# A change to a kernel

A Trainium2 kernel in raw Bass. Each change is traced through the code before it is run; then its result is given, and at the end why.

## The inputs

From the reference program:

~~~python
kernel_name = 'mk_metaformer_d4_conv_nchw384_r4_38385e'
~~~

The reference program's inputs, by name, type and shape:

~~~text
x: float32 [16, 96, 16, 16]
L0_conv_w_large: float32 [96, 1, 13, 13]
L0_conv_w_small: float32 [96, 1, 3, 3]
L0_conv_g_l: float32 [96]
L0_conv_b_l: float32 [96]
L0_conv_m_l: float32 [96]
L0_conv_v_l: float32 [96]
L0_conv_g_s: float32 [96]
L0_conv_b_s: float32 [96]
L0_conv_m_s: float32 [96]
L0_conv_v_s: float32 [96]
L0_conv_g_i: float32 [96]
L0_conv_b_i: float32 [96]
L0_conv_m_i: float32 [96]
L0_conv_v_i: float32 [96]
L0_ffn_gate_w: float32 [96, 4]
L0_ffn_gate_b: float32 [4]
L0_ffn_w1: float32 [4, 96, 384]
L0_ffn_b1: float32 [4, 384]
L0_ffn_w2: float32 [4, 384, 96]
L0_ffn_b2: float32 [4, 96]
L1_conv_Wq: float32 [96, 24]
L1_conv_q_scale: float32 [96]
L1_conv_q_bias: float32 [96]
L1_conv_Wk: float32 [96, 96]
L1_conv_k_scale: float32 [96]
L1_conv_k_bias: float32 [96]
L1_conv_Wv: float32 [192, 96]
L1_conv_v_scale: float32 [192]
L1_conv_v_bias: float32 [192]
L1_conv_Wp: float32 [24, 192]
L1_conv_p_scale: float32 [24]
L1_conv_p_bias: float32 [24]
L1_conv_Wo: float32 [96, 24]
L1_conv_o_scale: float32 [96]
L1_conv_o_bias: float32 [96]
L1_ffn_gate_w: float32 [96, 4]
L1_ffn_gate_b: float32 [4]
L1_ffn_w1: float32 [4, 96, 384]
L1_ffn_b1: float32 [4, 384]
L1_ffn_w2: float32 [4, 384, 96]
L1_ffn_b2: float32 [4, 96]
L2_conv_w_v: float32 [96, 1, 3, 3]
L2_conv_b_v: float32 [96]
L2_conv_w_q: float32 [96, 1, 3, 3]
L2_conv_b_q: float32 [96]
L2_conv_w_k: float32 [96, 1, 3, 3]
L2_conv_b_k: float32 [96]
L2_conv_w_off1: float32 [96, 1, 3, 3]
L2_conv_b_off1: float32 [96]
L2_conv_ln_g: float32 [96]
L2_conv_ln_b: float32 [96]
L2_conv_w_off2: float32 [2, 96]
L2_conv_w_out: float32 [96, 96]
L2_ffn_gate_w: float32 [96, 4]
L2_ffn_gate_b: float32 [4]
L2_ffn_w1: float32 [4, 96, 384]
L2_ffn_b1: float32 [4, 384]
L2_ffn_w2: float32 [4, 384, 96]
L2_ffn_b2: float32 [4, 96]
L3_conv_wq_dw: float32 [96, 1, 3, 3]
L3_conv_wq_bn_g: float32 [96]
L3_conv_wq_bn_b: float32 [96]
L3_conv_wq_bn_m: float32 [96]
L3_conv_wq_bn_v: float32 [96]
L3_conv_wq_pw: float32 [128, 96]
L3_conv_wkv_dw: float32 [96, 1, 3, 3]
L3_conv_wkv_bn_g: float32 [96]
L3_conv_wkv_bn_b: float32 [96]
L3_conv_wkv_bn_m: float32 [96]
L3_conv_wkv_bn_v: float32 [96]
L3_conv_wkv_pw: float32 [256, 96]
L3_conv_wo: float32 [96, 128]
L3_conv_bo: float32 [96]
L3_ffn_W1: float32 [384, 96]
L3_ffn_b1: float32 [384]
L3_ffn_W2: float32 [96, 384]
L3_ffn_b2: float32 [96]
~~~

## The kernel

This version passes the check below. Parts that the changes do not touch are left out, as marked.

~~~python
from contextlib import ExitStack
import numpy as np
import concourse.bass as bass
from concourse import mybir
F32 = mybir.dt.float32
F32R = mybir.dt.float32r
ALU = mybir.AluOpType
ACT = mybir.ActivationFunctionType
AX = mybir.AxisListType
P = 128
C = 96
CB = C + 1
NI = 16
SIDE = 16
PIX = SIDE * SIDE
NT = NI * PIX // P
HALF = C // 2
KL, KS = 13, 3
GC = P // SIDE
NG = C // GC
NE, HID = 4, 4 * C
KC = HID // P
GT = 4
GW = GT * P
# ... lines 25 to 30 stand in the diff
    if isinstance(count, int) and count <= 0:
        return
    eng.wait_ge(sem, count)
class Chain:
    def __init__(self, eng, sem, start=0):
        self.eng, self.sem, self.start, self.n = eng, sem, start, 0
    def sync(self, ins):
        ins.then_inc(self.sem, 1)
        self.n += 1
        self.eng.wait_ge(self.sem, self.start + self.n)
def layernorm_stats(dve, chain, tiles, stats, mean, var, eps, rows=P):
    n = len(tiles)
    for j, tile in enumerate(tiles):
        last = dve.bn_stats(stats[0:rows, j, :], tile)
# ... lines 45 to 52 left out
def layernorm_apply(dve, chain, tiles, outs, stats, mean, rstd, rows=P):
    n = len(tiles)
    s = stats[0:rows, 0:n, :]
    chain.sync(dve.tensor_tensor(mean[0:rows, 0:n], s[:, :, 1], s[:, :, 4], ALU.add))
    chain.sync(dve.tensor_scalar(mean[0:rows, 0:n], mean[0:rows, 0:n], 0.5, None, ALU.mult))
    for j, (tile, out) in enumerate(zip(tiles, outs)):
        last = dve.tensor_scalar(out, tile, mean[0:rows, j:j + 1], rstd[0:rows, j:j + 1],
                                 ALU.subtract, ALU.mult)
    return last
# ... lines 62 to 64 left out
    def sb(self, name, shape, dtype=F32):
        return self.ctx.enter_context(self.nc.sbuf_tensor(f"{self.tag}_{name}", shape, dtype))
# ... lines 67 to 73 left out
def load_weights(sp, T, A):
    def moe_weights(n):
        for t, name in zip(T["moe"][n], ("w1", "w2", "gw", "b2")):
            sp.dma_start(t[tuple(slice(None) for _ in t.shape)], A[f"{name}_{n}"]).then_inc(T["moe_in"][n], 16)
    moe_weights(0)
    for name in LATE:
# ... lines 80 to 82 left out
        else:
            sp.dma_start(t[tuple(slice(None) for _ in t.shape)], A[name]).then_inc(T["late_in"], 16)
    moe_weights(1)
    moe_weights(2)
class WeightWork:
    def __init__(self, s, T, bank):
        self.T, self.bank = T, bank
        self.w1, self.w2 = T["l3_w1"], T["l3_w2"]
        self.w2f = self.w2[:, :, :].rearrange("p k c -> p (k c)")
        self.ones = s.sb("ones", [P, P])
# ... lines 93 to 98 left out
        return self.w2[:, k, 0:QG * (C // QG)].rearrange("p (g r) -> p g r", g=QG)
    def dve_sums(self, dve, chain):
        T, rs, mu = self.T, self.rs, self.mu
        dve.memset(self.ones[:, :], 1.0)
        dve.memset(rs[:, :, :], 0.0)
# ... lines 104 to 110 stand in the diff
        g1 = self.w1[0:C, 0:QG * (HID // QG)].rearrange("c (g r) -> c g r", g=QG)
        dve.tensor_reduce(rs[0:C, 0, :], g1, AX.X, ALU.add)
        for k in range(KC):
            chain.sync(dve.tensor_reduce(mu[:, 0, :], self.w2_groups(k), AX.X, ALU.add))
            chain.sync(dve.tensor_tensor(rs[:, 1, :], rs[:, 1, :], mu[:, 0, :], ALU.add))
# ... lines 116 to 145 left out
def l0_conv(nc, T, A):
    with ExitStack() as ctx:
        s = Scope(nc, ctx, "l0c")
        x0 = s.sb("x0", [P, NT, C])
        xn = s.sb("xn", [P, 2, C, SIDE])
# ... lines 151 to 161 left out
        stats = s.sb("stats", [P, NT, 6])
        mean = s.sb("mean", [P, NT])
        var = s.sb("var", [P, NT])
        rstd = s.sb("rstd", [P, NT])
# ... lines 166 to 175 left out
        dve_step, band_done, full_done, xn_done = (s.sem(n) for n in
# ... lines 177 to 181 left out
        FG = 3
# ... lines 183 to 185 left out
        def _(sp):
# ... lines 187 to 189 left out
            sp.dma_start(T["ident"][:, :], A["ident"]).then_inc(ident_in, 16)
# ... lines 191 to 193 left out
            for k in range(2):
                chans = slice(k * HALF, (k + 1) * HALF)
                sp.wait_ge(back_out, (k + 1) * NG // 2)
                rows = [T["scratch"][h * (NI // 2) * PIX:(h + 1) * (NI // 2) * PIX, chans] for h in range(2)]
# ... lines 198 to 200 left out
                for h in range(2):
                    sp.wait_ge(stored[k][h], 16)
                    sp.dma_start(backB[:, h * NT // 2:(h + 1) * NT // 2, chans],
                                 rows[h].rearrange("(t p) c -> p t c", p=P)).then_inc(reread[k][h], 16)
        @block.gpsimd
        def _(pool):
# ... lines 207 to 211 left out
            for h in range(2):
                half = slice(h * SIDE, (h + 1) * SIDE)
                pool.wait_ge(ln_var, h + 1)
                pool.tensor_tensor(rstd[:, half], var[:, half], mhalf[:, 0:SIDE], ALU.pow).then_inc(ln_rstd, 1)
        @block.scalar
        def _(act):
# ... lines 218 to 222 left out
            def fill(chunk):
                groups = slice(chunk * FG, (chunk + 1) * FG)
                rows = slice(chunk * FG * KL, (chunk + 1) * FG * KL)
# ... lines 226 to 231 left out
            for g2 in range(NG // 2):
                act.wait_ge(turned, g2 + 1)
                act.activation(xt[:, 2 * g2:2 * g2 + 2, :, :].rearrange("p g i r -> p (g i r)"), tp[g2 % 2][:, :],
                               ACT.Copy).then_inc(xt_done, 1)
            act.wait_ge(band_done, 2)
            fill(1)
            for g in range(NG):
# ... lines 239 to 241 left out
                act.activation(conv[:, g % 2, :], cp[g % 2][:, 0:PIX], ACT.Identity,
                               bias=shift[:, 0, g:g + 1]).then_inc(conv_out, 1)
# ... lines 244 to 247 left out
        def _(dve):
# ... lines 249 to 280 left out
            for h, half in enumerate(halves):
                dve.wait_ge(ln_rstd, h + 1)
                layernorm_apply(dve, chain, tiles[half], [xn[:, h, :, t] for t in range(SIDE)],
                                stats[:, half, :], mean[:, half], rstd[:, half]).then_inc(xn_done, 1)
# ... lines 285 to 303 left out
        def _(pe):
            ident = T["ident"]
            pe.wait_ge(ident_in, 16)
            pe.wait_ge(xn_done, 2)
# ... lines 308 to 343 left out
def moe(nc, T, A, layer):
    w1, w2, gw, b2 = T["moe"][layer]
    X, ident = T["X"], T["ident"]
    STEPS = NT // GT
    UPS = 4
    with ExitStack() as ctx:
# ... lines 350 to 352 left out
        xn = s.sb("xn", [P, GT, C])
        xt = s.sb("xt", [CB, 2, GW])
        xh = s.sb("xh", [CB, 2, GW], F32R)
        xl = s.sb("xl", [CB, 2, GW], F32R)
        hid = s.sb("hid", [P, NE * KC, GW])
        stats = s.sb("stats", [P, GT, 6])
        mean = s.sb("mean", [P, GT])
        var = s.sb("var", [P, GT])
        rstd = s.sb("rstd", [P, GT])
# ... lines 362 to 376 left out
        (consts, var_done, rstd_done, logit_done, exp_done, dve_step, xn_done, turned, xt_done, xl_done, w_high,
         w_low, gates_in, gates_read, up_done, hid_done, down_done, added) = (s.sem(n) for n in names)
# ... lines 379 to 388 left out
        def _(pool):
            pool.memset(mhalf[:, :], -0.5)
            pool.memset(euler[:, :], float(np.e)).then_inc(consts, 1)
            pool.wait_ge(consts, 1)
            pool.memset(xt[C:CB, :, :], 1.0).then_inc(consts, 1)
            pool.wait_ge(consts, 2)
            def rstd_of(g):
                pool.wait_ge(var_done, g + 1)
                pool.tensor_tensor(rstd[:, :], var[:, :], mhalf[:, :], ALU.pow).then_inc(rstd_done, 1)
# ... lines 398 to 405 left out
        def _(dve):
            STATS, APPLY, GATES = 4, 2, 15
            EACH = STATS + APPLY + GATES + 2 * NE
            def stats_of(g, chain):
                layernorm_stats(dve, chain, [X[:, GT * g + j, :] for j in range(GT)], stats, mean, var, 1e-5)
                dve.sem_inc(var_done, 1)
            def apply_of(g, chain):
                wait(dve, rstd_done, g + 1)
                wait(dve, turned, g)
                layernorm_apply(dve, chain, [X[:, GT * g + j, :] for j in range(GT)],
                                [xn[:, j, :] for j in range(GT)], stats, mean, rstd).then_inc(xn_done, 1)
# ... lines 417 to 485 left out
            for e in range(NE):
                dve.wait_ge(w_high, e + 1)
                dve.tensor_tensor(expert(w1l, e), expert(w1, e), expert(w1h, e).bitcast(F32), ALU.subtract
                                  ).then_inc(w_low, 1)
# ... lines 490 to 492 left out
            base = chain.n
            steps(dve, step)
        @block.scalar
        def _(act):
# ... lines 497 to 503 left out
            def turned_out(g, p):
                wait(act, turned, g + 1)
                act.activation(xh[0:C, p, :], tp[0:C, :], ACT.Copy)
                act.activation(xt[0:C, p, :], tp[0:C, :], ACT.Copy).then_inc(xt_done, 1)
            act.wait_ge(T["moe_in"][layer], 64)
            act.wait_ge(consts, 2)
            act.activation(xh[C:CB, :, :], xt[C:CB, :, :], ACT.Copy)
            act.activation(xl[C:CB, :, :], xt[C:CB, :, :], ACT.Copy, scale=0.0)
            act.activation(expert(w1h, 0), expert(w1, 0), ACT.Copy).then_inc(w_high, 1)
            turned_out(0, 0)
            for e in range(1, NE):
                act.activation(expert(w1h, e), expert(w1, e), ACT.Copy).then_inc(w_high, 1)
# ... lines 516 to 526 left out
        def _(pe):
            def turn(g):
                wait(pe, xn_done, g + 1)
# ... lines 530 to 540 left out
            def ups(g, p, e):
                if e == 0:
                    wait(pe, xl_done, g + 1)
                for k in range(KC):
                    n = e * KC + k
                    wait(pe, hid_done, NE * KC * g + n - UPS + 1)
                    bank = up[n % UPS][:, :]
                    pe.matmul(bank, w1h[:, n, :], xh[:, p, :], start=True, stop=False)
                    pe.matmul(bank, w1l[:, n, :], xh[:, p, :], start=False, stop=False)
                    pe.matmul(bank, w1h[:, n, :], xl[:, p, :], start=False, stop=True).then_inc(up_done, 1)
# ... lines 551 to 559 left out
            def step(g, p, last):
                for e in range(1, NE):
                    if isinstance(g, int) and g == 0:
                        wait(pe, w_low, e + 1)
# ... lines 564 to 575 left out
            pe.wait_ge(w_low, 1)
            ups(0, 0, 0)
            steps(pe, step)
def l1_attention(nc, T, A):
    X, ident = T["X"], T["ident"]
    H, NB = HEADS, NI
    VW, VWIDE = DH + 1, 2 * DH
    VROW = (H - 1) * VW + VWIDE
    with ExitStack() as ctx:
# ... lines 585 to 592 stand in the diff
        nmax = s.sb("nmax", [P, 2, 2 * H])
        nmh = s.sb("nmh", [2 * H, PIX], F32R)
        nms = s.sb("nms", [P, PIX], F32R)
        pt = s.sb("pt", [P, 2, 2 * PIX])
        rinv = s.sb("rinv", [P, 2 * H])
        ro = s.sb("ro", [P, 2, H * DH])
        rt = s.sb("rt", [C, 2, PIX])
        u = s.sb("u", [DS, PIX])
        y0 = s.sb("y0", [P, 2, 2 * C])
        y1 = s.sb("y1", [P, 2 * C])
        stats = s.sb("stats", [P, 2, 6])
        mean = s.sb("mean", [P, 2])
        var = s.sb("var", [P, 2])
        rstd = s.sb("rstd", [P, 2])
        mhalf = s.sb("mhalf", [P, 2])
        sc_ps = [s.psum(f"sc{i}", [P, 512]) for i in range(2)]
        st_ps = [s.psum(f"st{i}", [P, 512]) for i in range(2)]
# ... lines 610 to 616 stand in the diff
        S = {n: s.sem(n) for n in names}
        block = ctx.enter_context(nc.Block())
        def images(eng, body, tail=1):
            for b in range(3):
                body(b, b % 2)
            with eng.Fori(1, (NB - tail - 1) // 2) as i:
                body(2 * i + 1, 1)
                body(2 * i + 2, 0)
            for b in range(NB - tail, NB):
                body(b, b % 2)
        def is_last(b, n=1):
            return isinstance(b, int) and b >= NB - n
        def operand(kind, b_par, h):
            g, lo = h // 2, KS3 * (h % 2)
            unit, col = (kind, g * PIX) if g < 2 else (2, kind * PIX)
            return qk[lo:lo + KS3, b_par, unit, col:col + PIX]
        @block.gpsimd
        def _(pool):
            pool.memset(mhalf[:, :], -0.5).then_inc(S["consts"], 1)
            pool.wait_ge(S["consts"], 1)
            with pool.Fori(0, NB) as b:
                pool.wait_ge(S["var_done"], b + 1)
# ... lines 639 to 653 stand in the diff
                    wait(dve, S["nm_in"], b)
                dve.tensor_reduce(nmax[:, :, h], sc_ps[h % 2][:, :].rearrange("p (t m) -> p t m", t=2),
                                  AX.X, ALU.max, negate=True).then_inc(S["maxed"], 1)
            def maxima(b):
                wait(dve, S["maxed"], H * (b + 1))
                dve.tensor_scalar(nmax[:, :, H:2 * H], nmax[:, :, 0:H], 1.0, None, ALU.mult
                                  ).then_inc(S["max_done"], 1)
            def maxima_low(b):
                wait(dve, S["nm_high"], b + 1)
                wait(dve, S["st_in"], H * b)
                dve.scalar_tensor_tensor(out=nms[0:2 * H, :], in0=nmh[:, :].bitcast(F32), scalar=low[0:2 * H, 2:3],
                                         in1=m1[0:2 * H, 0:PIX], op0=ALU.mult, op1=ALU.add
                                         ).then_inc(S["nm_done"], 1)
            def unit_low(b, p, n):
# ... lines 668 to 674 stand in the diff
                    last = dve.scalar_tensor_tensor(out=qk[:, p, n, cols], in0=high[:, n, cols].bitcast(F32),
                                                    scalar=low[:, kind:kind + 1], in1=bank[:, cols],
                                                    op0=ALU.mult, op1=ALU.add)
                last.then_inc(S["unit_done"], 1)
            def norm_heads(b, p, chain):
                wait(dve, S["valued"], H * (b + 1))
                wait(dve, S["ht_in"], b)
                o = o_ps[p][:, 0:2 * H * VW].rearrange("p (h d) -> p h d", d=VW)
# ... lines 683 to 690 left out
            def wp_out(b):
                wait(dve, S["wp_in"], b + 1)
                dve.tensor_scalar(u[:, :], m2[0:DS, 0:PIX], sp_[:, 0:1], sp_[:, 1:2], ALU.mult, ALU.add
                                  ).then_inc(S["wp_done"], 1)
            def wo_out(b, p, chain):
                wait(dve, S["wo_in"], b + 1)
                wait(dve, S["x_done"], b + 1)
                chain.sync(dve.tensor_tensor(y1[:, :], m2[:, 0:2 * C], y0[:, p, :], ALU.add))
                x = X[:, bass.ds(2 * b, 2), :].rearrange("p t c -> p (t c)")
                dve.scalar_tensor_tensor(out=x, in0=y1[:, :], scalar=0.0, in1=x, op0=ALU.max, op1=ALU.add
# ... lines 701 to 707 stand in the diff
                else:
                    chain.sync(dve.tensor_scalar(rinv[:, :], rinv[:, :], 1.0, None, ALU.mult))
                if not is_last(b):
                    unit_low(b + 1, 1 - p, 0)
                    unit_low(b + 1, 1 - p, 1)
                if not is_last(b, 2):
                    ln_stats(b + 2, chain)
                if not is_last(b):
# ... lines 716 to 727 left out
                    wo_out(b - 1, 1 - p, chain)
                else:
                    chain.sync(dve.tensor_scalar(rinv[:, :], rinv[:, :], 1.0, None, ALU.mult))
                if not is_last(b):
# ... lines 732 to 744 stand in the diff
                unit_low(0, 0, n)
            ln_stats(1, chain)
            ln_apply(1, chain)
# ... lines 748 to 756 stand in the diff
        @block.scalar
# ... lines 758 to 769 stand in the diff
                act.activation(nmh[:, :], m1[0:2 * H, 0:PIX], ACT.Copy).then_inc(S["nm_high"], 1)
            def values_out(b, p):
                wait(act, S["v_in"], b + 1)
                wait(act, S["valued"], H * (b - 1))
                for m in range(2):
                    last = act.activation(vs[:, p, m, 0:H * VW].rearrange("p (h d) -> p h d", d=VW)[:, :, 0:DH],
                                          m2[:, m * H * DH:(m + 1) * H * DH].rearrange("p (h d) -> p h d", d=DH),
                                          ACT.Copy)
                last.then_inc(S["v_done"], 1)
            def residual_out(b, p):
                wait(act, S["x_in"], b + 1)
                wait(act, S["wo_done"], b - 1)
                act.activation(y0[:, p, :], m1[:, 0:2 * C], ACT.Copy).then_inc(S["x_done"], 1)
            def heads_out(b):
                wait(act, S["ht_in"], b + 1)
                wait(act, S["wp_in"], b)
                act.activation(rt[:, :, :].rearrange("p a n -> p (a n)"), m1[0:C, :], ACT.Copy
                               ).then_inc(S["ht_done"], 1)
            def exps(b, h):
                n = H * b + h
                wait(act, S["st_in"], n + 1)
                wait(act, S["valued"], n - 1)
# ... lines 792 to 799 stand in the diff
                exps(b, 0)
                if not is_last(b):
                    unit_high(b + 1, 1)
                exps(b, 1)
                if not is_last(b):
                    unit_high(b + 1, 2)
                exps(b, 2)
                if not is_last(b):
                    values_out(b + 1, 1 - p)
                if not first:
                    heads_out(b - 1)
                exps(b, 3)
                exps(b, 4)
# ... lines 813 to 824 stand in the diff
            def turn_tokens(b):
                wait(pe, S["xn_done"], b + 1)
# ... lines 827 to 856 stand in the diff
                if h == 0:
                    wait(pe, S["unit_done"], 3 * (b + 1))
                wait(pe, S["maxed"], H * b + h - 1)
                for t in range(2):
# ... lines 861 to 869 left out
            def turned_scores(b, p, h):
                if h == 0:
                    wait(pe, S["nm_done"], b + 1)
                wait(pe, S["exped"], H * b + h - 1)
# ... lines 874 to 878 left out
            def values(b, p, h):
                wait(pe, S["exped"], H * b + h + 1)
# ... lines 881 to 889 left out
            def turn_heads(b):
                wait(pe, S["ro_done"], b + 1)
                wait(pe, S["nm_done"], min(b + 2, NB) if isinstance(b, int) else b + 2)
                wait(pe, S["unit_done"], 3 * min(b + 3, NB) if isinstance(b, int) else 3 * (b + 3))
# ... lines 894 to 899 left out
            def mix_heads(b):
                wait(pe, S["ht_done"], b + 1)
                wait(pe, S["v_done"], min(b + 3, NB) if isinstance(b, int) else b + 3)
                wait(pe, S["wo_done"], b)
                for a in range(2):
                    last = pe.matmul(m2[0:DS, 0:PIX], wp[:, a, :], rt[:, a, :], start=(a == 0), stop=(a == 1))
                last.then_inc(S["wp_in"], 1)
            def mix_out(b):
                wait(pe, S["wp_done"], b + 1)
                for t in range(2):
                    last = pe.matmul(m2[:, t * C:(t + 1) * C], u[:, t * P:(t + 1) * P], wo[:, :], start=True,
                                     stop=True)
# ... lines 912 to 919 stand in the diff
                if not last:
                    unit(b + 1, 0)
                turned_scores(b, p, 0)
                if not last:
# ... lines 924 to 943 left out
                    scores(b + 1, 1 - p, 2)
                    scores(b + 1, 1 - p, 3)
                values(b, p, 3)
                if not first:
# ... lines 948 to 967 stand in the diff
            mix_out(NB - 1)
NH2, HC2 = 12, 32
KSIDE = SIDE // 2
KPIX = KSIDE * KSIDE
# ... lines 972 to 978 left out
def l2_sample(nc, T, A, R):
    X, ident = T["X"], T["ident"]
    Q, K, V = R["Q"], R["K"], R["V"]
    TAPS = KS * KS
    with ExitStack() as ctx:
        s = Scope(nc, ctx, "l2s")
        taps, bias, lnp, woff, ref, coord = (T[f"l2_{n}"] for n in ("taps", "bias", "lnp", "woff", "ref", "coord"))
        diag = s.sb("diag", [P, 3, TAPS, C])
        xn = s.sb("xn", [P, 2, C])
# ... lines 988 to 998 left out
        stats = s.sb("stats", [P, 2, 6])
        mean = s.sb("mean", [P, 2])
        var = s.sb("var", [P, 2])
        rstd = s.sb("rstd", [P, 2])
# ... lines 1003 to 1013 left out
        S = {n: s.sem(n) for n in names}
        block = ctx.enter_context(nc.Block())
        @block.gpsimd
        def _(pool):
# ... lines 1018 to 1020 left out
            pool.memset(mhalf[:, :], -0.5).then_inc(S["consts"], 1)
            pool.wait_ge(S["consts"], 1)
            pool.memset(diag[C:P, :, :, :], 0.0).then_inc(S["consts"], 1)
            pool.wait_ge(S["consts"], 2)
            def tokens_rstd(b):
                wait(pool, S["var_done"], b + 1)
                pool.tensor_tensor(rstd[:, :], var[:, :], mhalf[:, :], ALU.pow).then_inc(S["rstd_done"], 1)
# ... lines 1028 to 1036 left out
        STATS, APPLY, TAPS_A, TAPS_B = 4, 2, 4, 3
        EACH = TAPS_A + STATS + TAPS_B + APPLY
        def images(eng, body):
            body(0, 0, False)
            body(1, 1, False)
            body(2, 0, False)
            with eng.Fori(1, NI // 2 - 1) as i:
                body(2 * i + 1, 1, False)
                body(2 * i + 2, 0, False)
            body(NI - 1, 1, True)
        @block.vector
        def _(dve):
            def ln_stats(b, chain):
                layernorm_stats(dve, chain, [X[:, 2 * b + t, :] for t in range(2)], stats, mean, var, 1e-6)
                dve.sem_inc(S["var_done"], 1)
            def ln_apply(b, chain):
                wait(dve, S["rstd_done"], b + 1)
                wait(dve, S["turned"], b)
                layernorm_apply(dve, chain, [X[:, 2 * b + t, :] for t in range(2)], [xn[:, t, :] for t in range(2)],
                                stats, mean, rstd).then_inc(S["xn_done"], 1)
# ... lines 1057 to 1067 left out
            def body(b, p, last):
# ... lines 1069 to 1093 left out
                dve.tensor_tensor(pos[:, :, :], gp[:, 0:2 * KPIX].rearrange("p (a n) -> p a n", a=2), ref[:, :, :],
                                  ALU.add).then_inc(S["pos_out"], 1)
                assert chain.n == EACH + (0 if last else STATS + APPLY) - 0, chain.n
            dve.wait_ge(S["consts"], 1)
# ... lines 1098 to 1108 left out
        def _(act):
            def tokens_out(b, p):
                wait(act, S["turned"], b + 1)
                wait(act, S["k_in"], b - 1)
                wait(act, S["val_done"], b - 1)
                act.activation(xp[0:C, p, 1:SIDE + 1, 1:SIDE + 1],
                               tp[0:C, 0:PIX].rearrange("c (y x) -> c y x", x=SIDE), ACT.Copy
                               ).then_inc(S["xp_done"], 1)
            def first_tap(b, p):
                wait(act, S["xp_done"], b + 1)
                wait(act, S["vt_in"], b - 1)
                act.activation(val[:, p, :].rearrange("c (y x) -> c y x", x=SIDE), xp[0:C, p, 0:SIDE, 0:SIDE],
                               ACT.Identity, scale=taps[:, 3, 0:1], bias=bias[:, 3:4]).then_inc(S["tap_done"], 1)
            def sampled_out(b):
                wait(act, S["smp_in"], b + 1)
                act.activation(V[:, b, :], sp_[0:C, 0:KPIX], ACT.Copy).then_inc(S["smp_out"], 1)
            def body(b, p, last):
# ... lines 1126 to 1145 left out
                for k, comp in enumerate((0, 1, 1)):
                    ins = act.activation(dist[:, k, :], th[:, comp, :], ACT.Abs, scale=(SIDE - 1) / 2,
                                         bias=coord[:, k:k + 1])
# ... lines 1149 to 1153 left out
            act.wait_ge(S["consts"], 1)
# ... lines 1155 to 1159 left out
        def _(pe):
            def turn(b):
                wait(pe, S["xn_done"], b + 1)
# ... lines 1163 to 1187 left out
            def body(b, p, last):
# ... lines 1189 to 1196 left out
                pe.transpose(fp[:, 0:C], off[:, :], ident[0:C, 0:C]).then_inc(S["on_in"], 1)
# ... lines 1198 to 1202 left out
                pe.transpose(fp[0:C, 0:P], on[:, :], ident[:, :]).then_inc(S["og_in"], 1)
# ... lines 1204 to 1212 left out
            pe.wait_ge(S["consts"], 2)
# ... lines 1214 to 1216 left out
def l2_mix(nc, T, A, R):
    X, ident = T["X"], T["ident"]
    Q, K, V = R["Q"], R["K"], R["V"]
    with ExitStack() as ctx:
# ... lines 1221 to 1237 left out
        S = {n: s.sem(n) for n in names}
        block = ctx.enter_context(nc.Block())
        PARTS = [(g, j) for g in range(N3) for j in range(4)]
        def rows(t, g, j, n):
            return t[HC2 * j:HC2 * (j + 1), :, g, 0:n]
# ... lines 1243 to 1250 left out
        def _(dve):
# ... lines 1252 to 1288 left out
            for n in range(NT // GT):
                dve.wait_ge(S["y_in"], n + 1)
                x = X[:, GT * n:GT * (n + 1), :].rearrange("p t c -> p (t c)")
                dve.tensor_tensor(x, yp[n % 2][:, 0:GT * C], x, ALU.add).then_inc(S["y_out"], 1)
        @block.scalar
        def _(act):
# ... lines 1295 to 1297 left out
            def scores_out(b, p):
                wait(act, S["at_in"], b + 1)
                wait(act, S["o_in"], b - 1)
                act.activation(at[:, p, :], ap_[p][0:HG * KP, 0:N3 * QP], ACT.Copy).then_inc(S["at_out"], 1)
# ... lines 1302 to 1376 left out
TG = GI * PIX // P
QB, Q_EPS = 128.0, 1e-5
def l3_conv(nc, T, A):
    X, ident = T["X"], T["ident"]
    TAPS = KS * KS
    VW = INNER + INNER + C
    with ExitStack() as ctx:
        s = Scope(nc, ctx, "l3c")
        taps, bn, wq, wkv, wvt, wo, bo, mask = (T[f"l3_{n}"] for n in
# ... lines 1386 to 1389 left out
        ones = s.sb("ones", [P, P])
        xn = s.sb("xn", [P, 2, C])
# ... lines 1392 to 1404 left out
        stats = s.sb("stats", [P, 2, 6])
        mean = s.sb("mean", [P, 2])
        var = s.sb("var", [P, 2])
        rstd = s.sb("rstd", [P, 2])
# ... lines 1409 to 1415 left out
        S = {n: s.sem(n) for n in names}
        block = ctx.enter_context(nc.Block())
        def images(eng, body):
            body(0, 0, False)
            body(1, 1, False)
            body(2, 0, False)
            with eng.Fori(1, NI // 2 - 1) as i:
                body(2 * i + 1, 1, False)
                body(2 * i + 2, 0, False)
            body(NI - 1, 1, True)
        @block.gpsimd
        def _(pool):
            pool.memset(xp[:, :, :, :], 0.0)
            pool.memset(ones[:, :], 1.0)
            pool.memset(mhalf[:, :], -0.5).then_inc(S["consts"], 1)
            pool.wait_ge(S["consts"], 1)
            pool.memset(diag[C:P, :, :], 0.0).then_inc(S["consts"], 1)
            pool.wait_ge(S["consts"], 2)
            pool.wait_ge(S["v_eps"], 1)
            pool.tensor_tensor(inv[:, :], shift[:, :], mhalf[0:C, :], ALU.pow).then_inc(S["bn_pow"], 1)
            with pool.Fori(0, NI) as b:
                pool.wait_ge(S["var_done"], b + 1)
                pool.tensor_tensor(rstd[:, :], var[:, :], mhalf[:, :], ALU.pow).then_inc(S["rstd_done"], 1)
                pool.wait_ge(S["xn_done"], b + 1)
# ... lines 1440 to 1442 left out
        LAST = 3
        EACH = LAST + 6 + TAPS - 2
        @block.vector
        def _(dve):
            def ln_stats(b, chain):
                layernorm_stats(dve, chain, [X[:, 2 * b + t, :] for t in range(2)], stats, mean, var, 1e-6)
                dve.sem_inc(S["var_done"], 1)
            def ln_apply(b, chain):
                wait(dve, S["rstd_done"], b + 1)
                wait(dve, S["turned"], b)
                layernorm_apply(dve, chain, [X[:, 2 * b + t, :] for t in range(2)], [xn[:, t, :] for t in range(2)],
                                stats, mean, rstd).then_inc(S["xn_done"], 1)
# ... lines 1455 to 1469 left out
            def body(b, p, last):
# ... lines 1471 to 1516 left out
            base = chain.n
# ... lines 1518 to 1529 left out
        def _(act):
            def tokens_out(b, p):
                wait(act, S["turned"], b + 1)
                wait(act, S["yq_in"], b - 1)
                wait(act, S["ykv_done"], b - 1)
                act.activation(xp[0:C, p, 1:SIDE + 1, 1:SIDE + 1],
                               tp[0:C, 0:PIX].rearrange("c (y x) -> c y x", x=SIDE), ACT.Copy
                               ).then_inc(S["xp_done"], 1)
            def first_tap(b, p):
                wait(act, S["xp_done"], b + 1)
                wait(act, S["kv_in"], b)
                act.activation(ykv[:, :].rearrange("c (y x) -> c y x", x=SIDE), xp[0:C, p, 0:SIDE, 0:SIDE],
                               ACT.Identity, scale=taps[:, 1, 0:1], bias=shift[:, 1:2]).then_inc(S["tap_done"], 1)
            def queries_out(b):
                wait(act, S["yq_in"], b + 1)
                act.activation(yq[:, :], cp[0:C, 0:PIX], ACT.Identity, bias=shift[:, 0:1]).then_inc(S["yq_out"], 1)
                wait(act, S["q_in"], b + 1)
                act.activation(q[:, :], tp[:, 0:PIX], ACT.Copy).then_inc(S["q_out"], 1)
# ... lines 1548 to 1559 left out
            def body(b, p, last):
# ... lines 1561 to 1575 left out
        def _(pe):
            def turn(b):
                wait(pe, S["xn_done"], b + 1)
# ... lines 1579 to 1591 left out
            def queries(b):
                wait(pe, S["yq_out"], b + 1)
                pe.matmul(tp[:, 0:PIX], wq[:, :], yq[:, :], start=True, stop=True).then_inc(S["q_in"], 1)
# ... lines 1595 to 1631 left out
            def body(b, p, last):
# ... lines 1633 to 1649 left out
            pe.wait_ge(S["consts"], 2)
# ... lines 1651 to 1657 left out
            pe.matmul(pp[:, 0:1], ones[:, :], dtot[:, :], start=True, stop=True).then_inc(S["m0_in"], 1)
def l3_ffn(nc, T, A, out):
    X, ident = T["X"], T["ident"]
    TOKS = TG * P
    MS = 2 * KC
    UPS = 3
    with ExitStack() as ctx:
# ... lines 1665 to 1667 left out
        xn = s.sb("xn", [P, TG, C])
# ... lines 1669 to 1675 left out
        stats = s.sb("stats", [P, TG, 6])
        mean = s.sb("mean", [P, TG])
        var = s.sb("var", [P, TG])
        rstd = s.sb("rstd", [P, TG])
# ... lines 1680 to 1687 left out
        S = {n: s.sem(n) for n in names}
# ... lines 1689 to 1699 left out
        def _(pool):
            pool.memset(inv_qb[:, :], 1.0 / QB)
            pool.memset(mhalf[:, :], -0.5).then_inc(S["consts"], 1)
            pool.wait_ge(S["consts"], 1)
            with pool.Fori(0, QG) as g:
                pool.wait_ge(S["var_done"], g + 1)
                pool.tensor_tensor(rstd[:, :], var[:, :], mhalf[:, :], ALU.pow).then_inc(S["rstd_done"], 1)
        @block.vector
        def _(dve):
            def ln(g, chain):
                tiles = [X[:, TG * g + j, :] for j in range(TG)]
                layernorm_stats(dve, chain, tiles, stats, mean, var, 1e-5)
                dve.sem_inc(S["var_done"], 1)
                wait(dve, S["rstd_done"], g + 1)
                wait(dve, S["turned"], g)
                layernorm_apply(dve, chain, tiles, [xn[:, j, :] for j in range(TG)], stats, mean, rstd
                                ).then_inc(S["xn_done"], 1)
# ... lines 1717 to 1777 left out
        def _(act):
            def tokens_out(g):
                wait(act, S["turned"], g + 1)
                wait(act, S["up_in"], MS * g)
                act.activation(xt[0:C, 0:512], tp[0][0:C, :], ACT.Copy)
                act.activation(xt[0:C, 512:TOKS], tp[1][0:C, 0:TB], ACT.Copy).then_inc(S["xt_done"], 1)
# ... lines 1784 to 1801 left out
        def _(pe):
# ... lines 1803 to 1811 left out
            def turn(g):
                wait(pe, S["xn_done"], g + 1)
# ... lines 1814 to 1834 left out
            pe.wait_ge(S["consts"], 1)
# ... lines 1836 to 1849 left out
def build(nc, A, out, phases=PHASES, load_x=False):
    with ExitStack() as ctx:
        s = Scope(nc, ctx, "all")
        T = {"X": s.sb("X", [P, NT, C]), "ident": s.sb("ident", [P, P])}
        T["scratch"] = nc.dram_tensor("conv_scratch", [NT * P, C], F32).ap()
        T["moe"] = [(s.sb(f"w1_{n}", [CB, NE * KC, P]), s.sb(f"w2_{n}", [P, NE * KC, C]),
                     s.sb(f"gw_{n}", [CB, NE]), s.sb(f"b2_{n}", [P, NE, C])) for n in range(3)]
        for name in LATE:
            shape = list(A[name].shape)
# ... lines 1859 to 1861 left out
        if load_x:
            ld = s.sem("ld")
            with nc.Block() as block:
                @block.sync
                def _(sp):
                    sp.dma_start(T["ident"][:, :], A["ident"]).then_inc(ld, 16)
# ... lines 1868 to 1890 left out
        before = nc.snapshot_sems()
# ... lines 1892 to 1918 left out
def layouts(v):
# ... lines 1920 to 1922 left out
    A = {"x_tokens": tokens(x), "ident": np.eye(P, dtype=f)}
# ... lines 1924 to 1929 left out
        for xi in range(SIDE):
# ... lines 1931 to 1942 left out
    for n in range(3):
# ... lines 1944 to 1948 left out
        A[f"gw_{n}"] = np.concatenate([g("gate_w"), g("gate_b").reshape(1, -1)])
        A[f"b2_{n}"] = np.ascontiguousarray(np.broadcast_to(g("b2")[None], (P, NE, C)))
    def stacked(w):
        w = w.reshape(w.shape[:-1] + (SG, 2, 1, KD))
        out = np.zeros(w.shape[:-4] + (SG, 2, KS3 // KD, KD), f)
# ... lines 1954 to 1982 stand in the diff
    A["l2_taps"] = np.stack([c[f"w_{k}"].reshape(C, KS * KS) for k in kinds], axis=1)
    A["l2_bias"] = np.stack([c[f"b_{k}"] for k in kinds], axis=1)
    A["l2_lnp"] = np.stack([c["ln_g"], c["ln_b"]], axis=1)
    A["l2_woff"] = np.repeat(c["w_off2"][::-1].T[:, :, None], P, axis=2)
    line = (np.linspace(0.5, KSIDE - 0.5, KSIDE) / KSIDE * 2 - 1).astype(f)
    ref = np.stack([np.tile(line, KSIDE), np.repeat(line, KSIDE)])
    A["l2_ref"] = np.broadcast_to(ref[None], (P, 2, KPIX))
    px, py = np.arange(P) % SIDE, np.arange(P) // SIDE
# ... lines 1991 to 2010 left out
    A = {name: nc.dram_tensor(name, a.shape, F32, kind="ExternalInput").ap() for name, a in arrays.items()}
# ... lines 2012 to 2015 left out
~~~

## The check

Each version is built for the chip and then run in the instruction-level simulator with its race detector on. The run must end, and the outputs must be finite and agree with the reference within bounds. A version can fail by a data race, a semaphore race, a deadlock, NaN or inf, wrong values, a read of memory that it has not written, or a refusal by the build. The simulator fills memory that was never written with NaN and refuses most reads of bytes that still belong to an earlier tile.

## Change 1, to the kernel above

~~~diff
--- before.py
+++ after.py
@@ -25,6 +25,7 @@
 HEADS, KD, DH = 6, 16, 32
 DS = C // 4
 SG = HEADS // 2
+CT = C + DS
 KS3 = 4 * KD
 BN_EPS = 1e-5
 def wait(eng, sem, count):
@@ -104,7 +105,7 @@
         chain.sync(dve.memset(self.sg[:, :, :], 0.0))
         dve.wait_ge(T["late_in"], 16 * len(LATE))
         wqk, wv, wx, wo = T["l1_wqk"], T["l1_wv"], T["l1_wx"], T["l1_wo"]
-        dve.tensor_tensor(wqk[0:C, :, :, :], wqk[0:C, :, :, :], T["l1_sqk"][:, :, :, :], ALU.mult)
+        dve.tensor_tensor(wqk[:, :, :, :], wqk[:, :, :, :], T["l1_sqk"][:, :, :, :], ALU.mult)
         dve.tensor_tensor(wv[0:C, :], wv[0:C, :], T["l1_sv"][:, :], ALU.mult)
         dve.tensor_tensor(wx[0:C, :], wx[0:C, :], T["l1_so"][:, :], ALU.mult)
         dve.tensor_tensor(wo[:, :], wo[:, :], T["l1_so"][0:DS, :], ALU.mult)
@@ -585,8 +586,10 @@
         s = Scope(nc, ctx, "l1c")
         wqk, wv, wp, sp_, wo, wx, low, sel = (T[f"l1_{n}"] for n in ("wqk", "wv", "wp", "sp", "wo", "wx", "low", "sel"))
         selr = s.sb("selr", [P, H, P], F32R)
-        xn = s.sb("xn", [P, 2, C])
+        wh, wl = (s.sb(n, [P, 2, SG, P], F32R) for n in ("wh", "wl"))
+        xn = s.sb("xn", [P, 2, P])
         xi = s.sb("xi", [P, PIX])
+        xh, xs, xl = (s.sb(n, [P, PIX], F32R) for n in ("xh", "xs", "xl"))
         high = s.sb("high", [P, 3, 2 * PIX], F32R)
         qk = s.sb("qk", [P, 2, 3, 2 * PIX], F32R)
         vs = s.sb("vs", [P, 2, 2, VROW])
@@ -610,7 +613,7 @@
         o_ps = [s.psum(f"o{i}", [P, 512]) for i in range(2)]
         m1 = s.psum("m1", [P, 512])
         m2 = s.psum("m2", [P, 512])
-        names = ("consts", "ready", "var_done", "rstd_done", "dve_step", "xn_done", "tok_in", "xi_done",
+        names = ("consts", "ready", "w_high", "w_low", "x_high", "x_low", "var_done", "rstd_done", "dve_step", "xn_done", "tok_in", "xi_done",
                  "unit_in", "unit_high", "unit_done", "v_in", "v_done", "x_in", "x_done", "scored", "maxed",
                  "max_done", "nm_in", "nm_high", "nm_done", "st_in", "exped", "valued", "ro_done", "ht_in",
                  "ht_done", "wp_in", "wp_done", "wo_in", "wo_done")
@@ -639,15 +642,24 @@
                 pool.tensor_tensor(rstd[:, :], var[:, :], mhalf[:, :], ALU.pow).then_inc(S["rstd_done"], 1)
         @block.vector
         def _(dve):
-            EACH = 4 + 2 + 2
+            EACH = 5 + 2 + 2
             def ln_stats(b, chain):
                 layernorm_stats(dve, chain, [X[:, 2 * b + t, :] for t in range(2)], stats, mean, var, 1e-6)
                 dve.sem_inc(S["var_done"], 1)
             def ln_apply(b, chain):
                 wait(dve, S["rstd_done"], b + 1)
                 wait(dve, S["tok_in"], b)
-                layernorm_apply(dve, chain, [X[:, 2 * b + t, :] for t in range(2)], [xn[:, t, :] for t in range(2)],
-                                stats, mean, rstd).then_inc(S["xn_done"], 1)
+                chain.sync(layernorm_apply(dve, chain, [X[:, 2 * b + t, :] for t in range(2)],
+                                           [xn[:, t, 0:C] for t in range(2)], stats, mean, rstd))
+                dve.tensor_scalar(xn[:, :, C:CT], xn[:, :, C - DS:C], 1.0, None, ALU.mult
+                                  ).then_inc(S["xn_done"], 1)
+            def tokens_low(b):
+                wait(dve, S["x_high"], b + 1)
+                wait(dve, S["x_in"], b)
+                dve.scalar_tensor_tensor(out=xs[:, :], in0=xh[:, :].bitcast(F32), scalar=low[:, 3:4],
+                                         in1=xi[:, :], op0=ALU.mult, op1=ALU.add)
+                dve.scalar_tensor_tensor(out=xl[:, :], in0=xh[:, :].bitcast(F32), scalar=-1.0,
+                                         in1=xi[:, :], op0=ALU.mult, op1=ALU.add).then_inc(S["x_low"], 1)
             def row_max(b, h):
                 wait(dve, S["scored"], H * b + h + 1)
                 if h == 0:
@@ -668,7 +680,7 @@
                 wait(dve, S["unit_high"], 3 * b + n + 1)
                 if n == 0:
                     wait(dve, S["st_in"], H * (b - 1))
-                bank = (m1, m2, m1)[n]
+                bank = (m2, m1, m2)[n]
                 for c in range(2) if n == 2 else (slice(0, 2),):
                     cols = slice(c * PIX, (c + 1) * PIX) if n == 2 else slice(0, 2 * PIX)
                     kind = c if n == 2 else n
@@ -701,7 +713,7 @@
                                          ).then_inc(S["wo_done"], 1)
             def body(b, p):
                 first = isinstance(b, int) and b == 0
-                chain = Chain(dve, S["dve_step"], base + b * EACH - (6 if is_last(b) else 0))
+                chain = Chain(dve, S["dve_step"], base + b * EACH - (7 if is_last(b) else 0))
                 maxima_low(b)
                 if not first:
                     norm_heads(b - 1, 1 - p, chain)
@@ -732,13 +744,21 @@
                     row_max(b + 1, 4)
                     row_max(b + 1, 5)
                     maxima(b + 1)
+                if not is_last(b, 2):
+                    tokens_low(b + 2)
             dve.memset(rinv[:, :], 1.0)
             dve.memset(vs[:, :, :, :], 1.0)
             chain = Chain(dve, S["dve_step"])
-            chain.sync(dve.memset(xi[C:P, :], 0.0))
-            dve.memset(xi[C:CB, :], 1.0)
+            chain.sync(dve.memset(xn[:, :, CT:P], 0.0))
+            dve.memset(xn[:, :, CT:CT + 1], 1.0)
             ln_stats(0, chain)
+            dve.wait_ge(S["w_high"], 1)
+            dve.scalar_tensor_tensor(out=wl[:, :, :, :].rearrange("p a g n -> p (a g n)"),
+                                     in0=wh[:, :, :, :].rearrange("p a g n -> p (a g n)").bitcast(F32), scalar=-1.0,
+                                     in1=wqk[:, :, :, :].rearrange("p a g n -> p (a g n)"),
+                                     op0=ALU.mult, op1=ALU.add).then_inc(S["w_low"], 1)
             ln_apply(0, chain)
+            tokens_low(0)
             dve.tensor_copy(selr[:, :, :], sel[:, :, :])
             dve.tensor_copy(nms[:, :], sel[:, 0:2, :].rearrange("p h n -> p (h n)")).then_inc(S["ready"], 1)
             for n in range(3):
@@ -748,9 +768,10 @@
             for h in range(H):
                 row_max(0, h)
             maxima(0)
+            tokens_low(1)
             base = chain.n
             images(dve, body, tail=3)
-            last = Chain(dve, S["dve_step"], base + NB * EACH - 2 * 6)
+            last = Chain(dve, S["dve_step"], base + NB * EACH - 2 * 7)
             norm_heads(NB - 1, 1, last)
             wp_out(NB - 1)
             wo_out(NB - 1, 1, last)
@@ -758,12 +779,15 @@
         def _(act):
             def tokens_out(b):
                 wait(act, S["tok_in"], b + 1)
+                wait(act, S["x_low"], b)
                 wait(act, S["x_in"], b)
-                act.activation(xi[0:C, :], m2[0:C, 0:PIX], ACT.Copy).then_inc(S["xi_done"], 1)
+                act.activation(xi[:, :], m2[:, 0:PIX], ACT.Copy).then_inc(S["xi_done"], 1)
+                wait(act, S["xi_done"], b + 1)
+                act.activation(xh[:, :], xi[:, :], ACT.Copy).then_inc(S["x_high"], 1)
             def unit_high(b, n):
                 wait(act, S["unit_in"], 3 * b + n + 1)
                 wait(act, S["unit_done"], 3 * (b - 1) + n + 1)
-                act.activation(high[:, n, :], (m1, m2, m1)[n][:, :], ACT.Copy).then_inc(S["unit_high"], 1)
+                act.activation(high[:, n, :], (m2, m1, m2)[n][:, :], ACT.Copy).then_inc(S["unit_high"], 1)
             def maxima_high(b):
                 wait(act, S["nm_in"], b + 1)
                 wait(act, S["nm_done"], b)
@@ -792,8 +816,6 @@
                 act.activation(pt[:, h % 2, :], st_ps[h % 2][:, :], ACT.Exp).then_inc(S["exped"], 1)
             def body(b, p):
                 first = isinstance(b, int) and b == 0
-                if not is_last(b):
-                    tokens_out(b + 1)
                 maxima_high(b)
                 if not is_last(b):
                     unit_high(b + 1, 0)
@@ -813,12 +835,17 @@
                 exps(b, 5)
                 if not is_last(b):
                     residual_out(b + 1, 1 - p)
+                if not is_last(b, 2):
+                    tokens_out(b + 2)
+            act.activation(wh[:, :, :, :].rearrange("p a g n -> p (a g n)"),
+                           wqk[:, :, :, :].rearrange("p a g n -> p (a g n)"), ACT.Copy).then_inc(S["w_high"], 1)
             tokens_out(0)
             for n in range(3):
                 unit_high(0, n)
             values_out(0, 0)
             residual_out(0, 0)
-            images(act, body)
+            tokens_out(1)
+            images(act, body, tail=3)
             heads_out(NB - 1)
         @block.tensor
         def _(pe):
@@ -827,30 +854,34 @@
                 wait(pe, S["v_done"], b)
                 wait(pe, S["wo_done"], b - 2)
                 for t in range(2):
-                    last = pe.transpose(m2[0:C, t * P:(t + 1) * P], xn[:, t, :], ident[:, :])
+                    last = pe.transpose(m2[:, t * P:(t + 1) * P], xn[:, t, :], ident[:, :])
                 last.then_inc(S["tok_in"], 1)
             def unit(b, n):
                 if n == 0:
-                    wait(pe, S["xi_done"], b + 1)
+                    wait(pe, S["w_low"], 1)
+                    wait(pe, S["x_low"], b + 1)
+                elif n == 1:
                     wait(pe, S["nm_done"], b)
                 else:
-                    wait(pe, S["unit_done"], 3 * b + (n + 1) // 2 - (n == 1))
+                    wait(pe, S["unit_done"], 3 * b + 1)
                 for c in range(2):
                     kind, g = ((0, c), (1, c), (c, 2))[n]
-                    last = pe.matmul((m1, m2, m1)[n][:, c * PIX:(c + 1) * PIX], wqk[:, kind, g, :], xi[:, :],
-                                     start=True, stop=True)
+                    passes = [(wh, xs), (wl, xs), (wh, xl)][0:2 + kind]
+                    for i, (w, x) in enumerate(passes):
+                        last = pe.matmul((m2, m1, m2)[n][:, c * PIX:(c + 1) * PIX], w[:, kind, g, :], x[:, :],
+                                         start=(i == 0), stop=(i == len(passes) - 1))
                 last.then_inc(S["unit_in"], 1)
             def value_tokens(b):
-                wait(pe, S["unit_done"], 3 * b + 2)
+                wait(pe, S["unit_done"], 3 * (b + 1))
                 for t in range(2):
-                    last = pe.matmul(m2[:, t * H * DH:(t + 1) * H * DH], xi[0:CB, t * P:(t + 1) * P], wv[:, :],
+                    last = pe.matmul(m2[:, t * H * DH:(t + 1) * H * DH], xi[0:CT + 1, t * P:(t + 1) * P], wv[:, :],
                                      start=True, stop=True)
                 last.then_inc(S["v_in"], 1)
             def residual(b):
                 wait(pe, S["unit_done"], 3 * (b + 1))
                 wait(pe, S["ht_done"], b - 1)
                 for t in range(2):
-                    last = pe.matmul(m1[:, t * C:(t + 1) * C], xi[0:CB, t * P:(t + 1) * P], wx[:, :],
+                    last = pe.matmul(m1[:, t * C:(t + 1) * C], xi[0:CT + 1, t * P:(t + 1) * P], wx[:, :],
                                      start=True, stop=True)
                 last.then_inc(S["x_in"], 1)
             def scores(b, p, h):
@@ -912,8 +943,6 @@
                 last.then_inc(S["wo_in"], 1)
             def body(b, p):
                 first, last = isinstance(b, int) and b == 0, is_last(b)
-                if not last:
-                    turn_tokens(b + 1)
                 if not first:
                     values(b - 1, 1 - p, H - 1)
                 turn_maxima(b)
@@ -948,20 +977,22 @@
                     mix_out(b - 1)
                 turned_scores(b, p, 5)
                 if not last:
+                    residual(b + 1)
                     scores(b + 1, 1 - p, 4)
                     scores(b + 1, 1 - p, 5)
+                if not is_last(b, 2):
+                    turn_tokens(b + 2)
                 values(b, p, 4)
-                if not last:
-                    residual(b + 1)
             turn_tokens(0)
             for n in range(3):
                 unit(0, n)
             value_tokens(0)
             residual(0)
+            turn_tokens(1)
             for h in range(H):
                 scores(0, 0, h)
             pe.wait_ge(S["ready"], 1)
-            images(pe, body)
+            images(pe, body, tail=3)
             values(NB - 1, 1, H - 1)
             turn_heads(NB - 1)
             mix_heads(NB - 1)
@@ -1954,29 +1985,31 @@
         out[..., 0:3, :] = w
         return out.reshape(w.shape[:-4] + (SG, P))
     c = {k[8:]: a for k, a in v.items() if k.startswith("L1_conv_")}
-    wq = np.zeros((CB, HEADS * KD), f)
-    wq[C - DS:C] = c["Wq"].T
-    wq[C] = c["q_bias"]
-    wk = np.concatenate([c["Wk"].T, c["k_bias"][None]])
-    A["l1_wqk"] = np.zeros((P, 2, SG, P), f)
-    A["l1_wqk"][0:CB] = stacked(np.stack([wq, wk], axis=1))
-    A["l1_sqk"] = np.broadcast_to(stacked(np.stack([c["q_scale"], c["k_scale"]]))[None], (C, 2, SG, P))
-    low = np.zeros((P, 3), f)
+    def rows(w, bias):
+        out = np.zeros((P, w.shape[1]), f)
+        out[C - len(w):C] = w
+        out[CT] = bias
+        return out
+    wq, wk = rows(c["Wq"].T, c["q_bias"]), rows(c["Wk"].T, c["k_bias"])
+    wq[C:CT] = wq[C - DS:C]
+    A["l1_wqk"] = stacked(np.stack([wq, wk], axis=1))
+    scale = np.ones((P, 2, HEADS * KD), f)
+    scale[0:CT] = np.stack([c["q_scale"], c["k_scale"]])
+    A["l1_sqk"] = stacked(scale)
+    low = np.zeros((P, 4), f)
     low[np.arange(P) // KD % 4 == 1, 0] = -1
     low[np.arange(P) // KD % 4 == 2, 1] = -1
     low[HEADS:2 * HEADS, 2] = -1
+    low[C:CT, 3] = -1
     A["l1_low"] = low
     A["l1_sel"] = np.zeros((P, HEADS, P), f)
     A["l1_sel"][0:2 * HEADS] = np.tile(np.eye(HEADS, dtype=f), (2, 1))[:, :, None]
-    A["l1_wv"] = np.concatenate([c["Wv"].T, c["v_bias"][None]])
+    A["l1_wv"] = rows(c["Wv"].T, c["v_bias"])[0:CT + 1]
     A["l1_sv"] = np.broadcast_to(c["v_scale"][None], (C, HEADS * DH))
     A["l1_wp"] = np.transpose(c["Wp"].T.reshape(2, C, DS), (1, 0, 2))
     A["l1_sp"] = np.stack([c["p_scale"], c["p_bias"]], axis=1)
     A["l1_wo"] = c["Wo"].T
-    wx = np.zeros((CB, C), f)
-    wx[C - DS:C] = c["Wo"].T
-    wx[C] = c["o_bias"]
-    A["l1_wx"] = wx
+    A["l1_wx"] = rows(c["Wo"].T, c["o_bias"])[0:CT + 1]
     A["l1_so"] = np.broadcast_to(c["o_scale"][None], (C, C))
     c = {k[8:]: a for k, a in v.items() if k.startswith("L2_conv_")}
     kinds = ("q", "k", "off1", "v")
~~~

### Trace

1. Hunks in order.
- `CT = C + DS` = 120.
- `wqk` is scaled over all 128 rows by a taller `l1_sqk`.
- New F32R tiles are `wh`, `wl` [128,2,3,128] and `xh`, `xs`, `xl` [128,256]; `xn` grows to [128,2,128].
- New semaphores are `w_high`, `w_low`, `x_high`, `x_low`.
- DVE: `EACH` 8→9, an extra copy in `ln_apply`, a new `tokens_low`, unit banks (m1,m2,m1)→(m2,m1,m2), chain offsets 6→7, and prologue changes.
- ACT: `tokens_out` writes `xi` and `xh`, moves from the head of a body (b+1) to its tail (b+2), and uses tail=3.
- PE: `turn_tokens` moves to the tail, `unit` runs two or three F32R passes, waits change, `residual` moves up, and K becomes 121.
- Host: padded weight rows, and a fourth `low` column.

2. Host layout. `rows` puts a weight of n rows at 96-n..95 and its bias at row 120. For q, rows 72..95 are filled and `wq[C:CT] = wq[C-DS:C]` repeats them at 96..119. `scale` is ones except rows 0..119, so the bias at 120 is not scaled, as before. `stacked` reshapes 96 into 3×2×1×16 and gives [128,2,3,128] for both arrays, matching the full-height multiply. `wv` and `wx` become 121 rows; their scaling still touches 0:96, and rows 96..119 are zero. These shapes agree with `xi[0:CT + 1, ...]`.

3. Is every column of `xn` written before the first transpose? The memset covers 120..127, a second sets column 120 to 1, `layernorm_apply` writes 0..95, and the added `tensor_scalar` writes 96..119 from 72..95. That copy reads what the last apply wrote, and `chain.sync(layernorm_apply(...))` orders the two. The two memsets are likewise separated by a sync. The increment of `xn_done` sits on the last DVE write. Rewriting `xn` waits `tok_in` ≥ b. No column is left as NaN.

4. Arithmetic. `low[96:120,3]` = -1, so `xs` is xi (rounded) on rows 0..95 and 120, and xi - xh on 96..119. For q, two passes give (wh+wl)·xh plus (wh+wl)·xl through the repeated rows. For k, rows 96..119 of the weight are zero, and the third pass wh·xl supplies the low part; only wl·xl is dropped. The `passes[0:2 + kind]` slice gives 2 for kind 0 and 3 for kind 1. For n=2, kind is c, so the halves get 2 and 3. `start` falls on i=0, and each half's group ends before the other's begins, so clearing the bank's bits disturbs no open sum; the Trainium skill's PSUM page says the data stays. Values hold.

5. Operands. `scalar_tensor_tensor` with an immediate and a bitcast F32R input, writing F32R, has printed parallels (`unit_low`, `wo_out`). Both matmul operands are F32R. `m2[:, t*P:(t+1)*P]` is 128×128 in one bank. All start at partition 0.

6. Space: wh+wl 6144 B, three x tiles 3072 B, `xn` +256 B, `low` +4 B: about 9.3 KiB per partition, in one phase's scope. Other printed tiles of that scope are a few tens of KiB beside X (12 KiB) and the MoE weights; no sign of the limit, though the full total cannot be formed.

7. Prologue order. ACT writes `wh` and raises `w_high`; DVE waits it, writes `wl`, raises `w_low`; PE `unit` waits `w_low` ≥ 1, which covers both. PE `turn_tokens(0)` waits `xn_done` 1. ACT `tokens_out(0)` waits tok_in 1, writes xi, waits its own `xi_done`, writes xh. DVE `tokens_low(0)` waits x_high 1 and raises x_low to 1; `unit(0,0)` goes. `unit(0,2)` waits unit_done 1. `value_tokens(0)` and `residual(0)` wait 3. `turn_tokens(1)` waits xn_done 2 and v_done 1; DVE's `ln_apply(1)` needs only tok_in 1. ACT `tokens_out(1)` waits tok_in 2, x_low 1, x_in 1. DVE row maxima finish, and `tokens_low(1)` waits x_high 2. No cycle.

8. Middle trip, b=5. `unit(6,0)` waits x_low 7, raised at the end of DVE body 4. At the PE tail, `residual(6)` waits unit_done 21 and ht_done 5; heads_out(4) stands before exps(5,3) on ACT. `turn_tokens(7)` waits xn_done 8, v_done 7 and wo_done 5, the last being wo_out(4), fed by mix_out(4) just before. `tokens_out(7)` then has tok_in 8, x_low 7, x_in 7. `tokens_low(7)` has x_high 8 and x_in 7. PE's scores(6,4) and (6,5) precede `turn_tokens(7)`, so the DVE row maxima ahead of `tokens_low` do not wait on it. The placement of `ln_apply(b+2)` is left out; the `EACH` sum places it in body b.

9. Could `xi`, `xh`, `xs` or `xl` be overwritten early? xi is read by ACT's copy into `xh` and then by `tokens_low(b-1)`, which waits for that copy's x_high (x_low ≥ b covers both), and by values and residual (x_in ≥ b). xh is read only by `tokens_low`. xs and xl are read by the units of b-1, which stand before residual(b-1) on PE; the TensorE page says matmuls complete in program order, so x_in ≥ b closes it.

10. Banks. m2 carries tokens, unit 0, unit 2, values, wp, mix. Unit 0 follows x_low, hence the ACT read of m2; unit 2 waits unit_done 3b+1; values now waits 3(b+1); mix_heads waits v_done; the next tokens wait wo_done. m1 carries maxima, unit 1, heads, residual: unit 1 waits nm_done b, after both maxima readers; heads waits 3(b+3) units; residual waits ht_done. Whether `turn_maxima` waits x_done is in left-out lines, but residual still precedes it.

11. Does the stronger `value_tokens` wait deadlock? It needs unit 2 issued earlier on PE, and exps(b,1) passed on ACT. The body position is left out. `turn_heads` already waits for all three units of b+1, and ACT takes values after unit_high 2 and exps 2, which suits units first; it cannot be confirmed.

12. Counts. Stats 4 + apply 3 + 2 = 9 = `EACH`. Body 14 lacks 7, so body 15 starts at base+135-7, and the tail chain at base+144-14. With tail=3, Fori covers 3..12 and 13, 14, 15 are plain ints with parity 1, 0, 1; `is_last(b, 2)` stops tokens after 15.

13. No fault is established. The riskiest access is `turn_tokens(b+2)` writing m2 right after the mix, closed by `wait(pe, S["wo_done"], b - 2)`. The residual doubt is the unseen place of `value_tokens`. The forecast is a pass.

Verdict before the run: it passes the check (chance of passing: 80 in 100).

### Result

The version passed the check.

## Why change 1 passed

A near version failed with a data race:

~~~text
PsumBankConflict: PSUM bank conflict (core 0): DVE READ(l1c_m2) and the earlier Activation READ(l1c_m2) both use PSUM bank 7, partitions 0-31, and nothing orders them: the earlier instruction is Activation instruction #178 and engine DVE is only synchronized with Activation instructions through #177.
Prior Instruction I-2932 : ACT Activation out=[dt.float32@l1c_xi_set:[[256, 128], [1, 256]]] in=[dt.float32@l1c_m2_set:[[512, 128], [1, 256]], 0, 1, 0] func=ActivationFunctionType.Copy  update:S[l1c_xi_done]++1
[cut]
~~~

From that version to this one:

~~~diff
--- before.py
+++ after.py
@@ -658,7 +658,7 @@
                 wait(dve, S["x_in"], b)
                 dve.scalar_tensor_tensor(out=xs[:, :], in0=xh[:, :].bitcast(F32), scalar=low[:, 3:4],
-                                         in1=m2[:, 0:PIX], op0=ALU.mult, op1=ALU.add)
+                                         in1=xi[:, :], op0=ALU.mult, op1=ALU.add)
                 dve.scalar_tensor_tensor(out=xl[:, :], in0=xh[:, :].bitcast(F32), scalar=-1.0,
-                                         in1=m2[:, 0:PIX], op0=ALU.mult, op1=ALU.add).then_inc(S["x_low"], 1)
+                                         in1=xi[:, :], op0=ALU.mult, op1=ALU.add).then_inc(S["x_low"], 1)
             def row_max(b, h):
                 wait(dve, S["scored"], H * b + h + 1)
@@ -781,7 +781,8 @@
                 wait(act, S["tok_in"], b + 1)
                 wait(act, S["x_low"], b)
-                act.activation(xh[:, :], m2[:, 0:PIX], ACT.Copy).then_inc(S["x_high"], 1)
                 wait(act, S["x_in"], b)
                 act.activation(xi[:, :], m2[:, 0:PIX], ACT.Copy).then_inc(S["xi_done"], 1)
+                wait(act, S["xi_done"], b + 1)
+                act.activation(xh[:, :], xi[:, :], ACT.Copy).then_inc(S["x_high"], 1)
             def unit_high(b, n):
                 wait(act, S["unit_in"], 3 * b + n + 1)
@@ -860,5 +861,4 @@
                     wait(pe, S["w_low"], 1)
                     wait(pe, S["x_low"], b + 1)
-                    wait(pe, S["xi_done"], b + 1)
                 elif n == 1:
                     wait(pe, S["nm_done"], b)
~~~

The easiest place to break was the `m2` bank between `tokens_out` and `tokens_low`. In the passing version ACT alone reads the token transpose out of PSUM. `act.activation(xi[:, :], m2[:, 0:PIX], ACT.Copy)` raises `xi_done`, ACT waits `xi_done` at b + 1, and only then builds `xh` from `xi` and raises `x_high`. DVE, released by `x_high`, takes `in1=xi[:, :]`, which is SBUF and already complete. The chain through `x_low` also lets `unit` drop its `xi_done` wait.

The near version copied `m2` to `xh`, raised `x_high`, then copied `m2` to `xi`. DVE used `in1=m2[:, 0:PIX]` after `x_high` alone, so the second ACT read was unordered with it. The message says this: the earlier instruction is I-2932, the copy into `l1c_xi`, ACT #178, with DVE synchronized only through #177, likely the `xh` copy. The DVE instruction is cut; likely it is the `xs` write.

The deciding rule is in the message and in the Trainium skill's PSUM page: two engines on one bank and quadrant collide, two reads included.

On a chip. No chip run of this version is shown, and a pass in the simulator leaves that open.

The trace in hindsight. Steps 7 and 10 carried the forecast: step 7 has ACT "writes xi, waits its own `xi_done`, writes xh", and step 10 orders unit 0 after "the ACT read of m2". Neither asked whether DVE reads that bank beside ACT, which is the near version's fault; step 13 put the risk at the `turn_tokens` write instead.

Step 7 is false in "needs only tok_in 1": `ln_apply(1)` also waits `rstd_done` at 2, which Pool raises after `var_done`. No cycle follows from it. Step 6 counts the 4 bytes of `low` in the phase's scope, but the code takes `low` from `T`; the total hardly moves.

The other counts hold on recounting: 9 steps for `EACH`, bodies 3..12 in the loop, waits 21 and 5 for `residual(6)`. Steps 8, 10 and 11 leaned on left-out lines; the run settles the `value_tokens` deadlock doubt and the `turn_maxima` order in the simulator only.

To carry over. When a change splits a PSUM tile into high and low parts on two engines, list every engine that reads that bank, and check that a semaphore raised after the last read by one engine precedes the first access by the other, read against read included.
